# A change to a kernel

A Trainium2 kernel in Tile for eight cores. Each change is traced through the code before it is run; then its result is given, and at the end why.

## The inputs

From the reference program:

~~~python
kernel_name = 'mk_prb_d1_jaxref_r4_463ead'
~~~

The reference program's inputs, by name, type and shape, before any split over the cores:

~~~text
L0_attn_q: bfloat16 [8, 512, 256]
L0_attn_k: bfloat16 [1, 1024, 256]
L0_attn_v: bfloat16 [1, 1024, 256]
L0_attn_scale_factor: bfloat16 [1]
L0_attn_dropout_p: bfloat16 [1]
L0_ffn_Wfc_s: bfloat16 [256, 1024]
L0_ffn_bfc_s: bfloat16 [1024]
L0_ffn_Wproj_s: bfloat16 [1024, 256]
L0_ffn_bproj_s: bfloat16 [256]
L0_ffn_Wr: bfloat16 [256, 8]
L0_ffn_Wfc: bfloat16 [8, 256, 1024]
L0_ffn_bfc: bfloat16 [8, 1024]
L0_ffn_Wproj: bfloat16 [8, 1024, 256]
L0_ffn_bproj: bfloat16 [8, 256]
~~~

## The kernel

This version passes the check below.

~~~python
import concourse.bass as bass
from concourse import mybir
from concourse.libnrt import PhysicalAddress, get_dma_mask_from_physical, logical_to_physical_core_id
from concourse.masks import make_identity
BF = mybir.dt.bfloat16
F32 = mybir.dt.float32
I32 = mybir.dt.int32
U32 = mybir.dt.uint32
ACT = mybir.ActivationFunctionType
ALU = mybir.AluOpType
AX = mybir.AxisListType
P, T, D, S, HID, NE = 128, 4, 256, 1024, 1024, 8
NH = HID // P
ROWS = 512
CBS = (40, 40, 40, 28, 20, 12, 8, 0)
CB = max(CBS)
C = P + CB
OV = ROWS - P
BOOST = (16384.0, 8192.0)
SYNC = mybir.DependencyInfo(mybir.DependencyClass.Sync, mybir.DependencyReason.DATA)
def input_shard_spec():
    return {"L0_attn_q": (("core_a", "core_b", "hbm"), None, None)}
def kernel(tc, ins, outs):
    nc = tc.nc
    out = outs[0]
    q, k, v = ins["L0_attn_q"], ins["L0_attn_k"], ins["L0_attn_v"]
    xs = nc.dram_tensor("xs_disp", [NE * ROWS, D], BF)
    ys = nc.dram_tensor("ys_disp", [NE * ROWS, D], BF)
    xsv = xs[:, :].rearrange("(g r) d -> g r d", g=NE // 2)
    ysv = ys[:, :].rearrange("(g r) d -> g r d", g=NE // 2)
    def rows_a(v, g):
        return v[g, 0:2 * P].rearrange("(r s) d -> r s d", s=2)
    def rows_b(v, g):
        return v[g, 2 * P:2 * P + 2 * CBS[2 * g]]
    with (
        tc.sbuf_pool(name="cst", bufs=1) as cst,
        tc.sbuf_pool(name="wk", bufs=2) as wk,
        tc.psum_pool(name="ps", bufs=2) as ps,
    ):
        def bank(shape, dt, name, tag):
            return ps.tile(shape, dt, name=name, tag=tag)
        def after(dma, inst):
            tc.add_manual_dep(dma.ins, inst.ins.name, SYNC, reason="keeps the DMA queues short while rows are dispatched")
        with tc.manual_schedule():
            x = cst.tile([P, T, D], BF, name="x")
            qv = q[0].rearrange("(t p) d -> p t d", p=P)
            nc.sync.dma_start(out=x[:, 0:2, :], in_=qv[:, 0:2, :])
            nc.scalar.dma_start(out=x[:, 2:4, :], in_=qv[:, 2:4, :])
            wr = cst.tile([P, 2, NE], BF, name="wr")
            nc.scalar.dma_start(out=wr[:], in_=ins["L0_ffn_Wr"].rearrange("(c p) e -> p c e", p=P))
            wfs = cst.tile([P, 2, HID], BF, name="wfs")
            nc.sync.dma_start(out=wfs[:], in_=ins["L0_ffn_Wfc_s"].rearrange("(c p) h -> p c h", p=P))
            wf = [cst.tile([P, 2, HID], BF, name=f"wf{e}") for e in range(NE)]
            wp = [cst.tile([P, NH, D], BF, name=f"wp{e}") for e in range(NE)]
            def src(w, e):
                return w[e] if e < 2 else w[bass.ds(at[e], 1)].rearrange("o a b -> (o a) b")
            def load_wf(e):
                return nc.sync.dma_start(out=wf[e][:], in_=src(ins["L0_ffn_Wfc"], e).rearrange("(c p) h -> p c h", p=P))
            def load_wp(e):
                return nc.sync.dma_start(out=wp[e][:], in_=src(ins["L0_ffn_Wproj"], e).rearrange("(h p) d -> p h d", p=P))
            load_wf(0)
            zero = cst.tile([P, 3 * D], BF, name="zero")
            nc.vector.memset(zero[:], 0.0)
            wt = cst.tile([P, 512], BF, name="wt")
            nc.vector.memset(wt[:], 0.0)
            bfr = cst.tile([72, P], BF, name="bfr")
            nc.sync.dma_start(out=bfr[0:64, :], in_=ins["L0_ffn_bfc"].rearrange("e (h p) -> (e h) p", p=P))
            nc.sync.dma_start(out=bfr[64:72, :], in_=ins["L0_ffn_bfc_s"].rearrange("(h p) -> h p", p=P))
            bp9 = cst.tile([P, D], BF, name="bp9")
            nc.gpsimd.memset(bp9[:], 0.0)
            ksb = cst.tile([P, 8, D], BF, name="ksb")
            wps = cst.tile([P, NH, D], BF, name="wps")
            vsb = cst.tile([P, 8, D], BF, name="vsb")
            nc.sync.dma_start(out=wps[:], in_=ins["L0_ffn_Wproj_s"].rearrange("(h p) d -> p h d", p=P))
            nc.sync.dma_start(out=xsv[1:, 0:2 * C].rearrange("g (p i) d -> p g (i d)", i=3),
                              in_=zero[0:2 * C // 3].unsqueeze(1).broadcast_to([2 * C // 3, NE // 2 - 1, 3 * D]))
            nc.sync.dma_start(out=ksb[:], in_=k[0].rearrange("(j p) d -> p j d", p=P))
            load_wp(0)
            load_wf(1)
            load_wp(1)
            ident = cst.tile([P, P], BF, name="ident")
            make_identity(nc, ident[:])
            onesf = cst.tile([1, P], F32, name="onesf")
            nc.vector.memset(onesf[:], 1.0)
            epst = cst.tile([P, 1], F32, name="epst")
            nc.vector.memset(epst[:], 1e-5)
            warm = cst.tile([P, 1], F32, name="warm")
            nc.scalar.activation(warm[:], epst[:], ACT.Sqrt, bias=epst[:])
            ones = cst.tile([P, P], BF, name="ones")
            nc.vector.memset(ones[:], 1.0)
            neg1 = cst.tile([P, P], BF, name="neg1")
            nc.vector.memset(neg1[:], -1.0)
            upper = cst.tile([P, P], BF, name="upper")
            nc.gpsimd.memset(upper[:], 1.0)
            nc.gpsimd.affine_select(out=upper[:], in_=upper[:], pattern=[[1, P]], compare_op=ALU.is_gt,
                                    fill=0.0, base=0, channel_multiplier=-1)
            eio = cst.tile([P, NE], F32, name="eio")
            nc.gpsimd.iota(eio[:], pattern=[[1, NE]], base=0, channel_multiplier=0, allow_small_or_imprecise_dtypes=True)
            ekey = cst.tile([P, NE], F32, name="ekey")
            nc.gpsimd.iota(ekey[:], pattern=[[1, NE]], base=0, channel_multiplier=0, allow_small_or_imprecise_dtypes=True)
            nc.gpsimd.tensor_scalar(out=ekey[:], in0=ekey[:], scalar1=1.0 / 16, scalar2=None, op0=ALU.mult)
            for e in range(2):
                nc.gpsimd.memset(ekey[:, e:e + 1], BOOST[e])
            sio = cst.tile([P, C], BF, name="sio")
            nc.gpsimd.iota(sio[:], pattern=[[1, C]], base=1, channel_multiplier=0, allow_small_or_imprecise_dtypes=True)
            g9 = cst.tile([P, T, P], BF, name="g9")
            nc.gpsimd.memset(g9[:], 0.0)
            nc.gpsimd.memset(g9[:, :, 8:9], 1.0)
            nc.gpsimd.dma_start(out=bp9[0:8, :], in_=ins["L0_ffn_bproj"][:, :])
            nc.gpsimd.dma_start(out=bp9[8:9, :], in_=ins["L0_ffn_bproj_s"][:].unsqueeze(0))
            warm_ps = bank([P, 512], F32, "warm_ps", "s")
            def heat(n):
                for i in range(n):
                    nc.tensor.matmul(warm_ps[:], lhsT=wt[:, 0:P], rhs=wt[:], start=True, stop=True)
            heat(5)
            st = cst.tile([P, T, 6], F32, name="st")
            mv = cst.tile([P, T, 2], F32, name="mv")
            nr = cst.tile([P, T, 2], F32, name="nr")
            for t in range(T + 1):
                if t < T:
                    nc.vector.bn_stats(out=st[:, t, :], in_=x[:, t, :])
                if t > 0:
                    nc.vector.bn_aggr(out=mv[:, t - 1, :], in_=st[:, t - 1, :])
            sd = cst.tile([P, T], F32, name="sd")
            xT = cst.tile([P, T, 2, P], BF, name="xT")
            for g in range(2):
                pt = bank([P, 4, P], BF, "xT_ps", "tr")
                for i in range(4):
                    t, c = 2 * g + i // 2, i % 2
                    nc.tensor.transpose(pt[:, i, :], x[:, t, c * P:(c + 1) * P], ident[:])
                if g:
                    nc.scalar.activation(sd[:], mv[:, :, 1], ACT.Sqrt, bias=epst[:])
                nc.scalar.copy(xT[:, 2 * g:2 * g + 2].rearrange("p t c n -> p (t c) n"), pt[:])
            heat(2)
            rt_ps = bank([P, T + 1, NE], F32, "rt_ps", "y")
            lg_ps, cs_ps = rt_ps[:, 0:T], rt_ps[:, T]
            for c in range(2):
                nc.tensor.matmul(cs_ps, lhsT=neg1[:], rhs=wr[:, c, :], start=(c == 0), stop=(c == 1))
            for t in range(T):
                for c in range(2):
                    nc.tensor.matmul(lg_ps[:, t, :], lhsT=xT[:, t, c, :], rhs=wr[:, c, :], start=(c == 0), stop=(c == 1))
            heat(1)
            nc.scalar.activation(warm[:], epst[:], ACT.Gelu_apprx_tanh)
            mcs = cst.tile([P, T, NE], F32, name="mcs")
            lg = cst.tile([P, T, NE], F32, name="lg")
            nc.vector.reciprocal(nr[:, :, 0], sd[:])
            nc.vector.scalar_tensor_tensor(out=nr[:, :, 1], in0=mv[:, :, 0], scalar=-1.0, in1=nr[:, :, 0],
                                           op0=ALU.mult, op1=ALU.mult)
            xn = [cst.tile([P, D], BF, name=f"xn{t}") for t in range(T)]
            for t in range(T):
                (nc.gpsimd if t == 3 else nc.vector).tensor_scalar(out=xn[t][:], in0=x[:, t, :], scalar1=nr[:, t, 0:1], scalar2=nr[:, t, 1:2],
                                        op0=ALU.mult, op1=ALU.add)
            nc.vector.tensor_tensor(out=mcs[:], in0=mv[:, :, 0:1].broadcast_to([P, T, NE]),
                                    in1=cs_ps.unsqueeze(1).broadcast_to([P, T, NE]), op=ALU.mult)
            nc.vector.tensor_tensor(out=lg[:], in0=lg_ps, in1=mcs[:], op=ALU.add)
            xnT = cst.tile([P, 2, T * P], BF, name="xnT")
            pts = [bank([P, T * P], BF, "xnT_ps", "tr") for c in range(2)]
            for t in range(T):
                for c in range(2):
                    nc.tensor.transpose(pts[c][:, t * P:(t + 1) * P], xn[t][:, c * P:(c + 1) * P], ident[:])
            mx = cst.tile([P, T, 8], F32, name="mx")
            ix = cst.tile([P, T, 8], U32, name="ix")
            nc.vector.tensor_copy(xnT[:, 0, :], pts[0][:])
            nc.scalar.copy(xnT[:, 1, :], pts[1][:])
            for t in range(T):
                nc.vector.max(mx[:, t, :], lg[:, t, :])
            mm = cst.tile([P, T, NE], BF, name="mm")
            nc.vector.tensor_tensor(out=mm[:], in0=lg[:], in1=mx[:, :, 1:2].broadcast_to([P, T, NE]), op=ALU.is_ge)
            bf_ps = bank([P, 72], BF, "bf_ps", "s")
            nc.tensor.transpose(bf_ps[:], bfr[:], ident[0:72, 0:72])
            bfc = cst.tile([P, 72], F32, name="bfc")
            nc.vector.tensor_copy(bfc[:], bf_ps[:])
            for t in range(T):
                nc.vector.max_index(ix[:, t, :], mx[:, t, :], lg[:, t, :])
            ixf = cst.tile([P, T, 2], F32, name="ixf")
            nc.vector.tensor_copy(ixf[:], ix[:, :, 0:2])
            m12 = cst.tile([P, 2, T, NE], F32, name="m12")
            eiob = eio[:].unsqueeze(1).broadcast_to([P, T, NE])
            for j in range(2):
                nc.vector.tensor_tensor(out=m12[:, j], in0=eiob, in1=ixf[:, :, j:j + 1].broadcast_to([P, T, NE]), op=ALU.is_equal)
            gd = cst.tile([P, T], F32, name="gd")
            nc.vector.tensor_tensor(out=gd[:], in0=mx[:, :, 0], in1=mx[:, :, 1], op=ALU.subtract)
            nc.vector.tensor_tensor(out=gd[:], in0=gd[:], in1=nr[:, :, 0], op=ALU.mult)
            kx_ps = bank([P, 16], F32, "kx_ps", "y")
            xt_ps, bc_ps = kx_ps[:, 0:8], kx_ps[:, 8:16]
            for j in range(8):
                nc.tensor.matmul(xt_ps[:, j:j + 1], lhsT=x[0:1, j // 2, (j % 2) * P:(j % 2 + 1) * P], rhs=ones[0:1, 0:1],
                                 start=True, stop=True)
            nc.tensor.matmul(bc_ps, lhsT=onesf[:], rhs=nr[0:1, :, :].rearrange("p t s -> p (t s)"), start=True, stop=True)
            hsh = cst.tile([P, NH, T * P], BF, name="hsh")
            last = [None]
            def shared1(h):
                h_ps = bank([P, T * P], F32, "hsh_ps", "hs"[h % 2])
                for c in range(2):
                    nc.tensor.matmul(h_ps[:], lhsT=wfs[:, c, h * P:(h + 1) * P], rhs=xnT[:, c, :], start=(c == 0), stop=(c == 1))
                last[0] = nc.scalar.activation(hsh[:, h, :], h_ps[:], ACT.Gelu_apprx_tanh, bias=bfc[:, 64 + h:65 + h])
            shared1(0)
            rk_ps = bank([P, T, NE], F32, "rk_ps", "y")
            n_ps = bank([P, NE], F32, "n_ps", "tr")
            for i in range(T):
                nc.tensor.matmul(n_ps[:], lhsT=ones[:], rhs=mm[:, i, :], start=(i == 0), stop=(i == T - 1))
            for t in range(T):
                nc.tensor.matmul(rk_ps[:, t, :], lhsT=upper[:], rhs=mm[:, t, :], start=True, stop=(t == 0))
                for i in range(t):
                    nc.tensor.matmul(rk_ps[:, t, :], lhsT=ones[:], rhs=mm[:, i, :], start=False, stop=(i == t - 1))
            for h in range(1, 4):
                shared1(h)
            key = cst.tile([P, NE], F32, name="key")
            nc.vector.tensor_tensor(out=key[:], in0=n_ps[:], in1=ekey[:], op=ALU.add)
            rkm = cst.tile([P, T, NE], F32, name="rkm")
            nc.vector.scalar_tensor_tensor(out=rkm[:], in0=rk_ps[:, 0:T], scalar=1.0, in1=mm[:], op0=ALU.add, op1=ALU.mult)
            sel = cst.tile([P, T, 2 * C], BF, name="sel")
            def onehot(i):
                t, s = divmod(i, 2)
                nc.vector.tensor_scalar(out=sel[:, t, s * C:(s + 1) * C], in0=sio[:],
                                        scalar1=rkm[:, t, s:s + 1], scalar2=None, op0=ALU.is_equal)
            big = cst.tile([P, NE, NE], F32, name="big")
            nc.vector.tensor_tensor(out=big[:], in0=key[:].unsqueeze(1).broadcast_to([P, NE, NE]),
                                    in1=key[:].unsqueeze(2).broadcast_to([P, NE, NE]), op=ALU.is_gt)
            top = cst.tile([P, 8], F32, name="top")
            order = cst.tile([P, 8], U32, name="order")
            nc.vector.max(top[:], key[:])
            posn = cst.tile([P, NE], I32, name="posn")
            with nc.allow_low_precision(reason="a sum of eight zeros and ones, exact in int32"):
                nc.vector.tensor_reduce(out=posn[:], in_=big[:], axis=AX.X, op=ALU.add)
            nc.vector.max_index(order[:], top[:], key[:])
            region = cst.tile([P, NE], I32, name="region")
            ebase = cst.tile([P, NE], I32, name="ebase")
            nc.vector.tensor_scalar(out=region[:], in0=posn[:], scalar1=1, scalar2=(2 * ROWS).bit_length() - 1,
                                    op0=ALU.arith_shift_right, op1=ALU.arith_shift_left)
            onehot(0)
            nc.vector.scalar_tensor_tensor(out=ebase[:], in0=posn[:], scalar=1, in1=region[:], op0=ALU.bitwise_and, op1=ALU.bitwise_or)
            onehot(1)
            pos = cst.tile([P, T, NE], F32, name="pos")
            nc.vector.scalar_tensor_tensor(out=pos[:], in0=rk_ps[:], scalar=2.0, in1=ebase[:].unsqueeze(1).broadcast_to([P, T, NE]),
                                           op0=ALU.mult, op1=ALU.add)
            onehot(2)
            slf = cst.tile([P, 2, T], F32, name="slf")
            tmp = cst.tile([P, 2, T, NE], F32, name="tmp")
            nc.vector.tensor_tensor(out=tmp[:], in0=m12[:], in1=pos[:].unsqueeze(1).broadcast_to([P, 2, T, NE]), op=ALU.mult)
            onehot(3)
            nc.vector.tensor_reduce(out=slf[:], in_=tmp[:], axis=AX.X, op=ALU.add)
            onehot(4)
            sli = cst.tile([P, 2, T], I32, name="sli")
            nc.vector.tensor_copy(sli[:], slf[:])
            for i in range(5, 8):
                onehot(i)
            scat = []
            flag = cst.tile([P, 2], F32, name="flag")
            sent = []
            for t in range(T):
                for j in range(2):
                    i = nc.gpsimd.indirect_dma_start(out=xs[:, :], out_offset=bass.IndirectOffsetOnAxis(ap=sli[:, j, t:t + 1], axis=0),
                                                     in_=xn[t][:], in_offset=None)
                    for o in scat:
                        tc.declare_no_dep(i.ins, o.ins, reason="distinct slot rows")
                    scat.append(i)
                    if len(scat) in (5, 8):
                        sent.append(nc.gpsimd.memset(flag[:, len(sent):len(sent) + 1], 0.0))
            for h in range(4, 6):
                shared1(h)
            caps = cst.tile([P, NE], F32, name="caps")
            for p in range(NE):
                nc.vector.memset(caps[:, p:p + 1], P + CBS[p] + 0.5 + (BOOST[p] if p < 2 else 0.0))
            gs = cst.tile([P, T, 2], F32, name="gs")
            gt = cst.tile([P, T], F32, name="gt")
            nc.scalar.activation(gt[:], gd[:], ACT.Tanh, scale=0.5)
            for h in range(6, NH):
                shared1(h)
            at = [nc.values_load(order[0:1, p:p + 1], engines=[mybir.EngineType.SP], min_val=0, max_val=NE - 1) if p > 1 else p
                  for p in range(NE)]
            after(load_wf(2), last[0])
            for hf in range(2):
                r = slice(hf * NH // 2, (hf + 1) * NH // 2)
                after(nc.sync.dma_start(out=wp[2][:, r, :], in_=src(ins["L0_ffn_Wproj"], 2).rearrange("(h p) d -> p h d", p=P)[:, r, :]), sent[hf])
            xa = cst.tile([P, NE, D], BF, name="xa")
            xb = cst.tile([2 * CB, NE // 2, D], BF, name="xb")
            def load_xs(g):
                nc.sync.dma_start(out=xa[:, 2 * g:2 * g + 2, :], in_=rows_a(xsv, g))
                nc.sync.dma_start(out=xb[0:2 * CBS[2 * g], g, :], in_=rows_b(xsv, g))
            load_xs(1)
            load_wf(3)
            load_xs(2)
            load_wp(3)
            load_wf(4)
            load_xs(3)
            load_wp(4)
            for e in range(5, NE):
                load_wf(e)
                load_wp(e)
            nc.sync.dma_start(out=vsb[:], in_=v[0].rearrange("(j p) d -> p j d", p=P))
            nc.vector.tensor_scalar(out=gs[:, :, 0], in0=gt[:], scalar1=0.5, scalar2=0.5, op0=ALU.mult, op1=ALU.add)
            nc.vector.tensor_scalar(out=gs[:, :, 1], in0=gt[:], scalar1=-0.5, scalar2=0.5, op0=ALU.mult, op1=ALU.add)
            dg = cst.tile([P, T, 2, P], BF, name="dg")
            gm = cst.tile([P, 2, T, NE], F32, name="gm")
            for j in range(2):
                nc.vector.tensor_tensor(out=gm[:, j], in0=m12[:, j], in1=gs[:, :, j:j + 1].broadcast_to([P, T, NE]), op=ALU.mult)
            nc.vector.tensor_tensor(out=g9[:, :, 0:8], in0=gm[:, 0], in1=gm[:, 1], op=ALU.add)
            ks = cst.tile([P, 8, D], BF, name="ks")
            kT = cst.tile([P, 2, S], BF, name="kT")
            def kscale(j):
                nc.vector.tensor_scalar(out=ks[:, j, :], in0=ksb[:, j, :], scalar1=scl[:, j // 2, j % 2:j % 2 + 1], scalar2=None,
                                        op0=ALU.mult)
            def ktrans(i):
                hf, c = divmod(i, 2)
                pt = bank([P, 512], BF, "kT_ps", "tr")
                for j in range(4):
                    nc.tensor.transpose(pt[:, j * P:(j + 1) * P], ks[:, 4 * hf + j, c * P:(c + 1) * P], ident[:])
                nc.vector.tensor_copy(kT[:, c, hf * 512:(hf + 1) * 512], pt[:])
            att = {}
            def qk(t, hf):
                if hf == 0:
                    att[t] = []
                s_ps = bank([P, 512], F32, "s_ps", "hs"[t % 2])
                for c in range(2):
                    nc.tensor.matmul(s_ps[:], lhsT=xnT[:, c, t * P:(t + 1) * P],
                                     rhs=kT[:, c, hf * 512:(hf + 1) * 512], start=(c == 0), stop=(c == 1))
                att[t].append(s_ps)
            def smax(t):
                nm2 = wk.tile([P, 2], F32, name="nm2")
                for hf in range(2):
                    nc.vector.tensor_reduce(out=nm2[:, hf:hf + 1], in_=att[t][hf][:], axis=AX.X, op=ALU.max, negate=True)
                nmax = wk.tile([P, 1], F32, name="nmax")
                nc.vector.tensor_tensor(out=nmax[:], in0=nm2[:, 0:1], in1=nm2[:, 1:2], op=ALU.min)
                att[t].append(nmax)
            def sexp(t):
                s0, s1, nmax = att[t]
                pr = wk.tile([P, S], BF, name="pr")
                den2 = wk.tile([P, 2], F32, name="den2")
                for hf in range(2):
                    nc.scalar.activation(pr[:, hf * 512:(hf + 1) * 512], (s0, s1)[hf][:], ACT.Exp, bias=nmax[:],
                                         accum_out=den2[:, hf:hf + 1])
                att[t] = (pr, den2)
            def tp(t):
                pr, den2 = att[t]
                pT = []
                for hf in range(2):
                    pT.append(wk.tile([P, 512], BF, name=f"pT{hf}"))
                    pt = bank([P, 512], BF, "pT_ps", ("tr", "y")[hf])
                    for j in range(4):
                        nc.tensor.transpose(pt[:, j * P:(j + 1) * P], pr[:, (4 * hf + j) * P:(4 * hf + j + 1) * P], ident[:])
                    (nc.scalar.copy if (t, hf) in ((1, 0), (3, 1)) else nc.vector.tensor_copy)(pT[hf][:], pt[:])
                rden = wk.tile([P, 1], F32, name="rden")
                nc.vector.tensor_tensor(out=rden[:], in0=den2[:, 0:1], in1=den2[:, 1:2], op=ALU.add)
                nc.vector.reciprocal(rden[:], rden[:])
                att[t] = (pT, rden)
            pre = [cst.tile([P, D], F32, name=f"pre{t}") for t in range(T)]
            base = [cst.tile([P, D], F32, name=f"base{t}") for t in range(T)]
            gs2 = cst.tile([P, T, 2], F32, name="gs2")
            sli2 = cst.tile([P, 2, T], I32, name="sli2")
            def by_expert():
                w = cst.tile([P, T], F32, name="w")
                dif = cst.tile([P, 2, T], F32, name="dif")
                sl2 = cst.tile([P, 2, T], F32, name="sl2")
                at12 = cst.tile([P, 2, T], F32, name="at12")
                nc.vector.tensor_tensor(out=tmp[:], in0=m12[:], in1=posn[:].unsqueeze(1).unsqueeze(1).broadcast_to([P, 2, T, NE]), op=ALU.mult)
                nc.vector.tensor_reduce(out=at12[:], in_=tmp[:], axis=AX.X, op=ALU.add)
                nc.vector.tensor_tensor(out=w[:], in0=at12[:, 0], in1=at12[:, 1], op=ALU.is_gt)
                nc.vector.tensor_tensor(out=dif[:, 0], in0=slf[:, 1], in1=slf[:, 0], op=ALU.subtract)
                nc.vector.tensor_tensor(out=dif[:, 1], in0=gs[:, :, 1], in1=gs[:, :, 0], op=ALU.subtract)
                nc.vector.tensor_tensor(out=dif[:], in0=dif[:], in1=w[:].unsqueeze(1).broadcast_to([P, 2, T]), op=ALU.mult)
                for j in range(2):
                    op = (ALU.add, ALU.subtract)[j]
                    nc.vector.tensor_tensor(out=sl2[:, j], in0=slf[:, j], in1=dif[:, 0], op=op)
                    nc.vector.tensor_tensor(out=gs2[:, :, j], in0=gs[:, :, j], in1=dif[:, 1], op=op)
                nc.vector.tensor_copy(sli2[:], sl2[:])
            def diag(t):
                for j in range(2):
                    nc.vector.tensor_scalar(out=dg[:, t, j, :], in0=ident[:], scalar1=gs2[:, t, j:j + 1], scalar2=None, op0=ALU.mult)
            def pv(t, dst, acc):
                pT, rden = att[t]
                o_ps = bank([P, D], F32, "o_ps", "tr")
                for j in range(8):
                    nc.tensor.matmul(o_ps[:], lhsT=pT[j // 4][:, j % 4 * P:(j % 4 + 1) * P], rhs=vsb[:, j, :], start=(j == 0), stop=(j == 7))
                nc.vector.scalar_tensor_tensor(out=dst[:], in0=o_ps[:], scalar=rden[:], in1=acc, op0=ALU.mult, op1=ALU.add)
            gT = cst.tile([P, T * P], BF, name="gT")
            fps = {}
            def shared2(t, lo=0, hi=NH + 1):
                if lo == 0:
                    fps[t] = bank([P, D], F32, "f_ps", "y")
                for h in range(lo, hi):
                    if h < NH:
                        a, b = hsh[:, h, t * P:(t + 1) * P], wps[:, h, :]
                    else:
                        a, b = gT[:, t * P:(t + 1) * P], bp9[:]
                    nc.tensor.matmul(fps[t][:], lhsT=a, rhs=b, start=(h == 0), stop=(h == NH))
                if hi == NH + 1:
                    nc.vector.tensor_tensor(out=base[t][:], in0=fps[t][:], in1=x[:, t, :], op=ALU.add)
            def addrows(t):
                fps[t] = bank([P, D], F32, "f_ps", "yhsh"[t])
                for j in range(2):
                    nc.tensor.matmul(fps[t][:], lhsT=dg[:, t, j, :], rhs=gat[t][j][:], start=(j == 0), stop=(j == 1))
            def dispatch0():
                xe[0] = wk.tile([P, 2, 2 * C], BF, name="xe")
                for c in range(2):
                    pt = bank([P, 2 * C], F32, "xd_ps", "tr")
                    for t in range(T):
                        nc.tensor.matmul(pt[:], lhsT=xn[t][:, c * P:(c + 1) * P], rhs=sel[:, t, :], start=(t == 0), stop=(t == T - 1))
                    (nc.vector.tensor_copy, nc.scalar.copy)[c](xe[0][:, c, :], pt[:])
            xe, hs, yt, yps, y_of = {}, {}, {}, {}, {}
            dispatch0()
            bc = cst.tile([P, T, 2], F32, name="bc")
            nc.vector.tensor_copy(bc[:].rearrange("p t s -> p (t s)"), bc_ps)
            scl = cst.tile([P, T, 2], F32, name="scl")
            nc.vector.tensor_tensor(out=scl[:], in0=xt_ps.rearrange("p (t c) -> p t c", c=2),
                                    in1=bc[:, :, 0:1].broadcast_to([P, T, 2]), op=ALU.mult)
            nc.vector.tensor_tensor(out=scl[:], in0=scl[:], in1=bc[:, :, 1:2].broadcast_to([P, T, 2]), op=ALU.add)
            gT_ps = bank([P, T * P], BF, "gT_ps", "y")
            for t in range(T):
                nc.tensor.transpose(gT_ps[:, t * P:(t + 1) * P], g9[:, t, :], ident[:])
            nc.vector.tensor_copy(gT[:], gT_ps[:])
            def xpose(g):
                pt = bank([P, 2, 2 * C], BF, "xe_ps", "tr")
                cb = CBS[2 * g]
                for c in range(2):
                    for s in range(2):
                        nc.tensor.transpose(pt[:, c, s * P:(s + 1) * P], xa[:, 2 * g + s, c * P:(c + 1) * P], ident[:])
                    nc.tensor.transpose(pt[:, c, 2 * P:2 * P + 2 * cb], xb[0:2 * cb, g, c * P:(c + 1) * P], ident[0:2 * cb, 0:2 * cb])
                xe[g] = wk.tile([P, 2, 2 * C], BF, name="xe")
                xv = xe[g][:].rearrange("p c (s n) -> p c s n", s=2)
                for s in range(2):
                    nc.vector.tensor_copy(xv[:, :, s, 0:P], pt[:, :, s * P:(s + 1) * P])
                    m = CBS[2 * g + s]
                    if m:
                        nc.vector.tensor_copy(xv[:, :, s, P:P + m], pt[:, :, 2 * P:2 * P + 2 * m].rearrange("p c (r s) -> p c r s", s=2)[:, :, :, s])
            bfq = cst.tile([P, NE - 2, NH], F32, name="bfq")
            def bias_order():
                oq = cst.tile([P, NE - 2, NE], F32, name="oq")
                nc.vector.tensor_tensor(out=oq[:], in0=posn[:].unsqueeze(1).broadcast_to([P, NE - 2, NE]),
                                        in1=eio[:, 2:].unsqueeze(2).broadcast_to([P, NE - 2, NE]), op=ALU.is_equal)
                bq = cst.tile([P, NE - 2, NH, NE], F32, name="bq")
                nc.vector.tensor_tensor(out=bq[:], in0=bfc[:, 0:64].rearrange("p (e h) -> p h e", h=NH).unsqueeze(1).broadcast_to([P, NE - 2, NH, NE]),
                                        in1=oq[:].unsqueeze(2).broadcast_to([P, NE - 2, NH, NE]), op=ALU.mult)
                nc.vector.tensor_reduce(out=bfq[:], in_=bq[:], axis=AX.X, op=ALU.add)
            def mm1(e, h):
                g, s = divmod(e, 2)
                if h == 0:
                    hs[e] = wk.tile([P, NH, C], BF, name="hs")
                h_ps = bank([P, C], F32, "h_ps", ("h", "tr" if e == NE - 1 else "s")[h // 2 % 2])
                m = P + CBS[e]
                for c in range(2):
                    nc.tensor.matmul(h_ps[:, 0:m], lhsT=wf[e][:, c, h * P:(h + 1) * P], rhs=xe[g][:, c, s * C:s * C + m],
                                     start=(c == 0), stop=(c == 1))
                nc.scalar.activation(hs[e][:, h, 0:m], h_ps[:, 0:m], ACT.Gelu_apprx_tanh,
                                     bias=bfc[:, e * 8 + h:e * 8 + h + 1] if e < 2 else bfq[:, e - 2, h:h + 1])
            plan = [(range(0, 6), ()), (range(6, 12), ()), (range(12, 16), ()),
                    ((), (0, 1)), ((), (2, 3)), ((), (4, 5)), ((), (6,)), ((), (7,))]
            plan_6 = [((), ()), ((), ()), (range(16), ()), ((), range(8)), ((), ()), ((), ()), ((), ()), ((), ())]
            plan_last = [((), (0, 1)), ((), (2, 3)), ((), (4,)), ((), (5,)), ((), (6,)), ((), (7,)), ((), ()), ((), ())]
            gat = [[cst.tile([P, D], BF, name=f"gat{t}{j}") for j in range(2)] for t in range(T)]
            early = []
            def gather(t, j):
                return nc.gpsimd.indirect_dma_start(out=gat[t][j][:], out_offset=None, in_=ys[:, :],
                                                    in_offset=bass.IndirectOffsetOnAxis(ap=sli2[:, j, t:t + 1], axis=0))
            def store(dst, src):
                i = nc.sync.dma_start(out=dst, in_=src)
                for o in early:
                    tc.declare_no_dep(i.ins, o.ins, reason="rows of other experts")
            def mm2(e, i):
                g, s = divmod(e, 2)
                m, mg = CBS[e], CBS[2 * g]
                alone = g == NE // 2 - 1
                if i == 0:
                    yps[e] = [None, None]
                    if m and (s == 0 or alone):
                        yt[g] = wk.tile([P, 2, 2 * CB], BF, name="yt")
                        if CBS[2 * g + 1] < mg and not alone:
                            nc.gpsimd.memset(yt[g][:], 0.0)
                b, a = {NE - 1: plan_last, NE - 2: plan_6}.get(e, plan)[i]
                if b and yps[e][0] is None:
                    yps[e][0] = bank([P, 2, CB], F32, "yb_ps", "y")
                if a and yps[e][1] is None:
                    yps[e][1] = bank([P, D], F32, "ya_ps", "y")
                for n in b:
                    c, h = divmod(n, NH)
                    nc.tensor.matmul(yps[e][0][:, c, 0:m], lhsT=wp[e][:, h, c * P:(c + 1) * P], rhs=hs[e][:, h, P:P + m],
                                     start=(h == 0), stop=(h == NH - 1))
                for h in a:
                    nc.tensor.matmul(yps[e][1][:], lhsT=hs[e][:, h, 0:P], rhs=wp[e][:, h, :], start=(h == 0), stop=(h == NH - 1))
                if b and b[-1] == 15 and alone:
                    nc.vector.tensor_copy(yt[g][:, :, 0:m], yps[e][0][:, :, 0:m])
                elif b and b[-1] == 15:
                    nc.vector.tensor_copy(yt[g][:, :, 0:2 * m].rearrange("p c (r s) -> p c r s", s=2)[:, :, :, s], yps[e][0][:, :, 0:m])
                if 7 in a:
                    ya = wk.tile([P, D], BF, name="ya", bufs=8)
                    nc.vector.tensor_copy(ya[:], yps[e][1][:])
                    store(rows_a(ysv, g)[:, s, :], ya[:])
                if i == (3 if e == NE - 2 else 6) and m and (s or alone):
                    n = m if alone else 2 * mg
                    yr_ps = bank([n, D], BF, "yr_ps", "tr")
                    for c in range(2):
                        nc.tensor.transpose(yr_ps[:, c * P:(c + 1) * P], yt[g][:, c, 0:n], ident[:])
                    yb = wk.tile([2 * CB, D], BF, name="yb", bufs=4)
                    nc.vector.tensor_copy(yb[0:n], yr_ps[:])
                    dst = rows_b(ysv, g)
                    if alone:
                        dst = dst.rearrange("(r s) d -> r s d", s=2)[:, s, :]
                    store(dst, yb[0:n])
            novi = cst.tile([P, 1], I32, name="novi")
            late = cst.tile([P, 8], U32, name="late")
            def overflow(n):
                oio = cst.tile([P, OV], F32, name="oio")
                nc.gpsimd.iota(oio[:], pattern=[[1, OV]], base=P + 1, channel_multiplier=0, allow_small_or_imprecise_dtypes=True)
                yov = ys[:, :].rearrange("(g r s) d -> g s r d", s=2, r=ROWS)
                with tc.For_i(0, n) as i:
                    p = nc.values_load(late[0:1, bass.ds(i, 1)], min_val=0, max_val=NE - 1)
                    e = nc.values_load(order[0:1, bass.ds(p, 1)], min_val=0, max_val=NE - 1)
                    wfo = wk.tile([P, 2, HID], BF, name="wfo", bufs=1)
                    nc.sync.dma_start(out=wfo[:], in_=ins["L0_ffn_Wfc"][bass.ds(e, 1)].rearrange("o (c p) h -> p (o c) h", p=P))
                    wpo = wk.tile([P, NH, D], BF, name="wpo", bufs=1)
                    nc.sync.dma_start(out=wpo[:], in_=ins["L0_ffn_Wproj"][bass.ds(e, 1)].rearrange("o (h p) d -> p (o h) d", p=P))
                    bo = wk.tile([P, NH], F32, name="bo", bufs=1)
                    nc.vector.tensor_copy(bo[:], bfc[:, bass.ds(e * 8, NH)])
                    ro = wk.tile([P, T, 1], F32, name="ro", bufs=1)
                    nc.vector.tensor_copy(ro[:], rkm[:, :, bass.ds(e, 1)])
                    so = wk.tile([P, T, OV], BF, name="so", bufs=1)
                    for t in range(T):
                        nc.vector.tensor_scalar(out=so[:, t, :], in0=oio[:], scalar1=ro[:, t, :], scalar2=None, op0=ALU.is_equal)
                    xo = wk.tile([P, 2, OV], BF, name="xo", bufs=1)
                    for c in range(2):
                        pt = bank([P, OV], F32, "xo_ps", "tr")
                        for t in range(T):
                            nc.tensor.matmul(pt[:], lhsT=xn[t][:, c * P:(c + 1) * P], rhs=so[:, t, :], start=(t == 0), stop=(t == T - 1))
                        nc.vector.tensor_copy(xo[:, c, :], pt[:])
                    ho = wk.tile([P, NH, OV], BF, name="ho", bufs=1)
                    for h in range(NH):
                        h_ps = bank([P, OV], F32, "ho_ps", "hs"[h % 2])
                        for c in range(2):
                            nc.tensor.matmul(h_ps[:], lhsT=wfo[:, c, h * P:(h + 1) * P], rhs=xo[:, c, :], start=(c == 0), stop=(c == 1))
                        nc.scalar.activation(ho[:, h, :], h_ps[:], ACT.Gelu_apprx_tanh, bias=bo[:, h:h + 1])
                    for lo in range(0, OV, P):
                        m = min(P, OV - lo)
                        y_ps = bank([P, D], F32, "yo_ps", "tr")
                        for h in range(NH):
                            nc.tensor.matmul(y_ps[0:m, :], lhsT=ho[:, h, lo:lo + m], rhs=wpo[:, h, :], start=(h == 0), stop=(h == NH - 1))
                        yo = wk.tile([P, D], BF, name="yo")
                        nc.vector.tensor_copy(yo[0:m, :], y_ps[0:m, :])
                        nc.sync.dma_start(out=yov[bass.ds(p // 2, 1), bass.ds(p % 2, 1), P + lo:P + lo + m, :].rearrange("o a r d -> (o a r) d"), in_=yo[0:m, :])
            def overflowing():
                ov = cst.tile([P, 8], F32, name="ov")
                nc.vector.tensor_tensor(out=ov[:], in0=top[:], in1=caps[:], op=ALU.is_gt)
                nov = cst.tile([P, 1], F32, name="nov")
                nc.vector.tensor_reduce(out=nov[:], in_=ov[:], axis=AX.X, op=ALU.add)
                nc.vector.scalar_tensor_tensor(out=ov[:], in0=eio[:], scalar=1.0, in1=ov[:], op0=ALU.add, op1=ALU.mult)
                otop = cst.tile([P, 8], F32, name="otop")
                nc.vector.max(otop[:], ov[:])
                nc.vector.max_index(late[:], otop[:], ov[:])
                nc.vector.tensor_copy(novi[:], nov[:])
            for e in range(NE + 1):
                if e == 0:
                    shared2(0, 0, 2)
                if e == 2:
                    for i in range(3):
                        mm2(1, i)
                for i in range(8):
                    if e < NE:
                        mm1(e, i)
                    if e > 0 and (e != 2 or i > 2):
                        mm2(e - 1, i)
                    if i == 4 and e in (3, 5):
                        xpose((e + 1) // 2)
                    if e == 0:
                        kscale(i)
                        if i > 1:
                            shared2(0, i, i + 1)
                    if e == 1 and i < T:
                        ktrans(i)
                    if e == 1 and i == T:
                        overflowing()
                    if e == 3 and i == 0:
                        by_expert()
                    if e == 4 and i < T:
                        diag(i)
                if e == NE - 1:
                    early += [gather(0, 0), gather(1, 0)]
                if e == 0:
                    shared2(0, NH)
                if e == 1:
                    qk(0, 0)
                    qk(0, 1)
                    smax(0)
                    sexp(0)
                    bias_order()
                    shared2(1)
                    n = nc.values_load(novi[0:1, 0:1], min_val=0, max_val=NE)
                    with tc.If(n > 0):
                        overflow(n)
                    shared2(2)
                    xpose(1)
                    tp(0)
            for t, j in ((0, 1), (1, 1), (2, 0), (2, 1), (3, 0), (3, 1)):
                gather(t, j)
            fin = [cst.tile([P, D], BF, name=f"fin{t}") for t in range(T)]
            every = [cst.tile([P, 8, D], BF, name=f"every{t}") for t in range(T)]
            def finish(t):
                nc.vector.tensor_tensor(out=fin[t][:], in0=pre[t][:], in1=fps[t][:], op=ALU.add)
            qk(1, 0)
            qk(1, 1)
            smax(1)
            sexp(1)
            qk(2, 0)
            qk(2, 1)
            smax(2)
            pv(0, pre[0], base[0][:])
            shared2(3, 0, 4)
            qk(3, 0)
            qk(3, 1)
            smax(3)
            tp(1)
            sexp(2)
            shared2(3, 4)
            pv(1, pre[1], base[1][:])
            addrows(0)
            finish(0)
            tp(2)
            sexp(3)
            addrows(1)
            finish(1)
            pv(2, pre[2], base[2][:])
            tp(3)
            addrows(2)
            finish(2)
            addrows(3)
            nc.vector.tensor_tensor(out=pre[3][:], in0=fps[3][:], in1=base[3][:], op=ALU.add)
            pv(3, fin[3], pre[3][:])
        ov = out.rearrange("r (t p) d -> t p r d", p=P)
        with tc.collective(replica_groups=[list(range(8))], shared_outs=[e[:] for e in every], sems=T) as cc:
            for arm in tc.SwitchCoreId([mybir.EngineType.Pool, mybir.EngineType.SP], n=128):
                me = arm.logical % 8
                if me:
                    tgt = logical_to_physical_core_id(arm.logical - me, arm.node_id_4)
                    pa = PhysicalAddress.from_phys(tgt, node_id=arm.node_id_4)
                    mask = get_dma_mask_from_physical(int(arm) % 128, tgt)
                    for t in range(T):
                        cc.remote_dma(every[t][:, me, :], fin[t][:], remote_sem=cc.sems[t], pid=pa.pnc,
                                      routing_id=pa.rid, dma_engine_mask=mask)
                else:
                    cc.wait_entry_barrier(synchronizes=[e[:] for e in every])
                    src = [logical_to_physical_core_id(arm.logical + s, arm.node_id_4) for s in range(1, 8)]
                    inc = sum(bin(get_dma_mask_from_physical(s, int(arm) % 128)).count("1") for s in src)
                    for t in range(T):
                        nc.sync.dma_start(out=ov[t][:, 0, :], in_=fin[t][:])
                        cc.wait_inc(cc.sems[t], inc, acquire=[every[t][:]])
                        nc.sync.dma_start(out=ov[t][:, 1:8, :], in_=every[t][:, 1:8, :])
~~~

## The check

Each version is built for the chip and then run in the instruction-level simulator with its race detector on. The run must end, and the outputs must be finite and agree with the reference within bounds. A version can fail by a data race, a semaphore race, a deadlock, NaN or inf, wrong values, a read of memory that it has not written, or a refusal by the build. The simulator fills memory that was never written with NaN and refuses most reads of bytes that still belong to an earlier tile. Tile gives a tile its slot at its first write; tiles of one tag take their slots in the order in which the code first writes them, while other ready work may be reordered; a deadlock over slots is found when the kernel is built.

## Change 1, to the kernel above

~~~diff
--- before.py
+++ after.py
@@ -58,14 +58,14 @@
                 return nc.sync.dma_start(out=wf[e][:], in_=src(ins["L0_ffn_Wfc"], e).rearrange("(c p) h -> p c h", p=P))
             def load_wp(e):
                 return nc.sync.dma_start(out=wp[e][:], in_=src(ins["L0_ffn_Wproj"], e).rearrange("(h p) d -> p h d", p=P))
+            bfr = cst.tile([72, P], BF, name="bfr")
+            nc.sync.dma_start(out=bfr[0:64, :], in_=ins["L0_ffn_bfc"].rearrange("e (h p) -> (e h) p", p=P))
+            nc.sync.dma_start(out=bfr[64:72, :], in_=ins["L0_ffn_bfc_s"].rearrange("(h p) -> h p", p=P))
             load_wf(0)
             zero = cst.tile([P, 3 * D], BF, name="zero")
             nc.vector.memset(zero[:], 0.0)
             wt = cst.tile([P, 512], BF, name="wt")
             nc.vector.memset(wt[:], 0.0)
-            bfr = cst.tile([72, P], BF, name="bfr")
-            nc.sync.dma_start(out=bfr[0:64, :], in_=ins["L0_ffn_bfc"].rearrange("e (h p) -> (e h) p", p=P))
-            nc.sync.dma_start(out=bfr[64:72, :], in_=ins["L0_ffn_bfc_s"].rearrange("(h p) -> h p", p=P))
             bp9 = cst.tile([P, D], BF, name="bp9")
             nc.gpsimd.memset(bp9[:], 0.0)
             ksb = cst.tile([P, 8, D], BF, name="ksb")
@@ -104,33 +104,53 @@
             sio = cst.tile([P, C], BF, name="sio")
             nc.gpsimd.iota(sio[:], pattern=[[1, C]], base=1, channel_multiplier=0, allow_small_or_imprecise_dtypes=True)
             g9 = cst.tile([P, T, P], BF, name="g9")
-            nc.gpsimd.memset(g9[:], 0.0)
-            nc.gpsimd.memset(g9[:, :, 8:9], 1.0)
-            nc.gpsimd.dma_start(out=bp9[0:8, :], in_=ins["L0_ffn_bproj"][:, :])
-            nc.gpsimd.dma_start(out=bp9[8:9, :], in_=ins["L0_ffn_bproj_s"][:].unsqueeze(0))
             warm_ps = bank([P, 512], F32, "warm_ps", "s")
             def heat(n):
                 for i in range(n):
                     nc.tensor.matmul(warm_ps[:], lhsT=wt[:, 0:P], rhs=wt[:], start=True, stop=True)
-            heat(5)
+            heat(4)
             st = cst.tile([P, T, 6], F32, name="st")
             mv = cst.tile([P, T, 2], F32, name="mv")
             nr = cst.tile([P, T, 2], F32, name="nr")
-            for t in range(T + 1):
-                if t < T:
-                    nc.vector.bn_stats(out=st[:, t, :], in_=x[:, t, :])
-                if t > 0:
-                    nc.vector.bn_aggr(out=mv[:, t - 1, :], in_=st[:, t - 1, :])
+            xn = [cst.tile([P, D], BF, name=f"xn{t}") for t in range(T)]
+            def stats(t):
+                nc.vector.bn_stats(out=st[:, t, :], in_=x[:, t, :])
+            def aggr(t):
+                nc.vector.bn_aggr(out=mv[:, t, :], in_=st[:, t, :])
             sd = cst.tile([P, T], F32, name="sd")
+            def std(r):
+                nc.scalar.activation(sd[:, r], mv[:, r, 1], ACT.Sqrt, bias=epst[:])
+            def rstd(r):
+                nc.vector.reciprocal(nr[:, r, 0], sd[:, r])
+            def shift(r):
+                nc.vector.scalar_tensor_tensor(out=nr[:, r, 1], in0=mv[:, r, 0], scalar=-1.0, in1=nr[:, r, 0],
+                                               op0=ALU.mult, op1=ALU.mult)
+            def norm(t):
+                (nc.gpsimd if t == 3 else nc.vector).tensor_scalar(out=xn[t][:], in0=x[:, t, :], scalar1=nr[:, t, 0:1],
+                                                                   scalar2=nr[:, t, 1:2], op0=ALU.mult, op1=ALU.add)
+            stats(0)
+            stats(1)
+            aggr(0)
+            aggr(1)
             xT = cst.tile([P, T, 2, P], BF, name="xT")
             for g in range(2):
                 pt = bank([P, 4, P], BF, "xT_ps", "tr")
                 for i in range(4):
                     t, c = 2 * g + i // 2, i % 2
                     nc.tensor.transpose(pt[:, i, :], x[:, t, c * P:(c + 1) * P], ident[:])
-                if g:
-                    nc.scalar.activation(sd[:], mv[:, :, 1], ACT.Sqrt, bias=epst[:])
                 nc.scalar.copy(xT[:, 2 * g:2 * g + 2].rearrange("p t c n -> p (t c) n"), pt[:])
+                std(slice(2 * g, 2 * g + 2))
+                if g == 0:
+                    stats(2)
+                    stats(3)
+                    rstd(slice(0, 2))
+                    aggr(2)
+                    shift(slice(0, 2))
+                    aggr(3)
+                    norm(0)
+                    norm(1)
+            rstd(slice(2, 4))
+            shift(slice(2, 4))
             heat(2)
             rt_ps = bank([P, T + 1, NE], F32, "rt_ps", "y")
             lg_ps, cs_ps = rt_ps[:, 0:T], rt_ps[:, T]
@@ -139,17 +159,15 @@
             for t in range(T):
                 for c in range(2):
                     nc.tensor.matmul(lg_ps[:, t, :], lhsT=xT[:, t, c, :], rhs=wr[:, c, :], start=(c == 0), stop=(c == 1))
-            heat(1)
             nc.scalar.activation(warm[:], epst[:], ACT.Gelu_apprx_tanh)
+            norm(2)
+            norm(3)
+            nc.gpsimd.memset(g9[:], 0.0)
+            nc.gpsimd.memset(g9[:, :, 8:9], 1.0)
+            nc.gpsimd.dma_start(out=bp9[0:8, :], in_=ins["L0_ffn_bproj"][:, :])
+            nc.gpsimd.dma_start(out=bp9[8:9, :], in_=ins["L0_ffn_bproj_s"][:].unsqueeze(0))
             mcs = cst.tile([P, T, NE], F32, name="mcs")
             lg = cst.tile([P, T, NE], F32, name="lg")
-            nc.vector.reciprocal(nr[:, :, 0], sd[:])
-            nc.vector.scalar_tensor_tensor(out=nr[:, :, 1], in0=mv[:, :, 0], scalar=-1.0, in1=nr[:, :, 0],
-                                           op0=ALU.mult, op1=ALU.mult)
-            xn = [cst.tile([P, D], BF, name=f"xn{t}") for t in range(T)]
-            for t in range(T):
-                (nc.gpsimd if t == 3 else nc.vector).tensor_scalar(out=xn[t][:], in0=x[:, t, :], scalar1=nr[:, t, 0:1], scalar2=nr[:, t, 1:2],
-                                        op0=ALU.mult, op1=ALU.add)
             nc.vector.tensor_tensor(out=mcs[:], in0=mv[:, :, 0:1].broadcast_to([P, T, NE]),
                                     in1=cs_ps.unsqueeze(1).broadcast_to([P, T, NE]), op=ALU.mult)
             nc.vector.tensor_tensor(out=lg[:], in0=lg_ps, in1=mcs[:], op=ALU.add)
@@ -166,10 +184,7 @@
                 nc.vector.max(mx[:, t, :], lg[:, t, :])
             mm = cst.tile([P, T, NE], BF, name="mm")
             nc.vector.tensor_tensor(out=mm[:], in0=lg[:], in1=mx[:, :, 1:2].broadcast_to([P, T, NE]), op=ALU.is_ge)
-            bf_ps = bank([P, 72], BF, "bf_ps", "s")
-            nc.tensor.transpose(bf_ps[:], bfr[:], ident[0:72, 0:72])
             bfc = cst.tile([P, 72], F32, name="bfc")
-            nc.vector.tensor_copy(bfc[:], bf_ps[:])
             for t in range(T):
                 nc.vector.max_index(ix[:, t, :], mx[:, t, :], lg[:, t, :])
             ixf = cst.tile([P, T, 2], F32, name="ixf")
@@ -181,12 +196,6 @@
             gd = cst.tile([P, T], F32, name="gd")
             nc.vector.tensor_tensor(out=gd[:], in0=mx[:, :, 0], in1=mx[:, :, 1], op=ALU.subtract)
             nc.vector.tensor_tensor(out=gd[:], in0=gd[:], in1=nr[:, :, 0], op=ALU.mult)
-            kx_ps = bank([P, 16], F32, "kx_ps", "y")
-            xt_ps, bc_ps = kx_ps[:, 0:8], kx_ps[:, 8:16]
-            for j in range(8):
-                nc.tensor.matmul(xt_ps[:, j:j + 1], lhsT=x[0:1, j // 2, (j % 2) * P:(j % 2 + 1) * P], rhs=ones[0:1, 0:1],
-                                 start=True, stop=True)
-            nc.tensor.matmul(bc_ps, lhsT=onesf[:], rhs=nr[0:1, :, :].rearrange("p t s -> p (t s)"), start=True, stop=True)
             hsh = cst.tile([P, NH, T * P], BF, name="hsh")
             last = [None]
             def shared1(h):
@@ -194,6 +203,9 @@
                 for c in range(2):
                     nc.tensor.matmul(h_ps[:], lhsT=wfs[:, c, h * P:(h + 1) * P], rhs=xnT[:, c, :], start=(c == 0), stop=(c == 1))
                 last[0] = nc.scalar.activation(hsh[:, h, :], h_ps[:], ACT.Gelu_apprx_tanh, bias=bfc[:, 64 + h:65 + h])
+            bf_ps = bank([P, 72], BF, "bf_ps", "s")
+            nc.tensor.transpose(bf_ps[:], bfr[:], ident[0:72, 0:72])
+            nc.vector.tensor_copy(bfc[:], bf_ps[:])
             shared1(0)
             rk_ps = bank([P, T, NE], F32, "rk_ps", "y")
             n_ps = bank([P, NE], F32, "n_ps", "tr")
@@ -205,6 +217,12 @@
                     nc.tensor.matmul(rk_ps[:, t, :], lhsT=ones[:], rhs=mm[:, i, :], start=False, stop=(i == t - 1))
             for h in range(1, 4):
                 shared1(h)
+            kx_ps = bank([P, 16], F32, "kx_ps", "y")
+            xt_ps, bc_ps = kx_ps[:, 0:8], kx_ps[:, 8:16]
+            for j in range(8):
+                nc.tensor.matmul(xt_ps[:, j:j + 1], lhsT=x[0:1, j // 2, (j % 2) * P:(j % 2 + 1) * P], rhs=ones[0:1, 0:1],
+                                 start=True, stop=True)
+            nc.tensor.matmul(bc_ps, lhsT=onesf[:], rhs=nr[0:1, :, :].rearrange("p t s -> p (t s)"), start=True, stop=True)
             key = cst.tile([P, NE], F32, name="key")
             nc.vector.tensor_tensor(out=key[:], in0=n_ps[:], in1=ekey[:], op=ALU.add)
             rkm = cst.tile([P, T, NE], F32, name="rkm")
~~~

### Trace

1. The diff in order, without judgement.
   - (a) `bfr` and its two sync-queue DMAs move ahead of `load_wf(0)`.
   - (b) The two `g9` memsets and the two `bp9` DMAs leave their place on GpSimd and return after `norm(3)`.
   - (c) `heat(5)` becomes `heat(4)`, and `heat(1)` goes (`warm_ps`, tag `s`).
   - (d) Statistics become helpers. `sd`, `nr` and `mv` are handled as slices 0:2 and 2:4, and `xn` is made earlier.
   - (e) The full-width reciprocal, shift and `xn` loop go, replaced by `rstd`, `shift` and `norm`.
   - (f) The `bf_ps` transpose (tag `s`) and the `bfc` copy move to just before `shared1(0)`.
   - (g) `kx_ps` (tag `y`) and its nine matmuls move after `shared1(3)`, hence after `rk_ps`.

2. Hunk (a). Rows 0:64 and 64:72 of `bfr` are both written by DMA, and the first reader is `nc.tensor.transpose(bf_ps[:], bfr[:], ident[0:72, 0:72])`, traced later. The sources are kernel inputs, and nothing on the sync queue feeds them. The move only delays `load_wf(0)`. All 72 rows read are written.

3. Hunk (b). Could `bp9` rows be cleared after the DMA? `nc.gpsimd.memset(bp9[:], 0.0)` is still traced before both DMAs, so the recorded write-after-write order is memset, then DMA. The first reader is `shared2(0, NH)` at e = 0, much later. For `g9`, the memset to 0 and the memset of column 8 precede `nc.vector.tensor_tensor(out=g9[:, :, 0:8], ...)`, which follows the eight scatters in the text. The transposes of `g9` are later still. Every column 0..127 has a writer. GpSimd now waits at `norm(3)` before these memsets. `norm(3)` needs `nr[:, 3, :]` from `rstd` and `shift` of slice 2:4 on VectorE, and neither needs `g9` or `bp9`. No cycle.

4. Hunk (c). `warm_ps` is only a target of `start=True, stop=True` matmuls and nobody reads it. Its last write is now in `heat(2)`, so its `s` slot frees earlier. `wt` is still set to zero before the first of them. The count bears on clock warmth only.

5. Hunk (d), first trip g = 0. `stats(0)`, `stats(1)`, `aggr(0)` and `aggr(1)` write `st[:, 0:2]` and `mv[:, 0:2, :]`. On ScalarE come the copy of `xT` tiles 0 and 1, then `std(slice(0, 2))`, reading `mv[:, 0:2, 1]` of shape [128, 2] into `sd[:, 0:2]`. `epst` was set before. VectorE then issues `stats(2)`, `stats(3)`, `rstd(slice(0, 2))`, `aggr(2)`, `shift(slice(0, 2))`, `aggr(3)`, `norm(0)`, `norm(1)`. `aggr(2)` reads `st[:, 2, :]`, written by `stats(2)`, and `shift` reads `nr[:, 0:2, 0]`, written by `rstd`. Each producer is traced before its consumer.

6. Is there a same-engine read-after-write without a wait, for example `shift` to `norm(0)`, where a `[P,1]` scalar operand follows its writer? The Trainium skill's VectorE page says the drain does not make that safe without a semaphore. Here the accesses are Tile tiles, whose read-after-write dependencies are recorded and turned into semaphores, and the old code had the same kind of pair. `aggr(3)` sits between `shift` and `norm(0)` as well. Closed by the recorded tile dependency.

7. Second trip g = 1. PE transposes tiles 2 and 3, ScalarE copies, then `std(slice(2, 4))` reads `mv[:, 2:4, 1]`, written by `aggr(2)` and `aggr(3)`, both traced in the g = 0 trip. After the loop `rstd(slice(2, 4))` and `shift(slice(2, 4))` fill `nr[:, 2:4, :]`. Could VectorE and ScalarE wait on each other? ScalarE's `std(0:2)` waits for `aggr(1)`; VectorE's `rstd(0:2)` waits for `std(0:2)`; ScalarE's `std(2:4)` waits for `aggr(3)`, which waits for `rstd(0:2)` by queue order. The chain goes forward and ends.

8. Hunk (e). `sd` columns 0..3 are all written, as are `nr[:, 0..3, 0..1]`. `norm(0)`, `norm(1)` and `norm(2)` run on VectorE and `norm(3)` on GpSimd, with SBUF operands only, so the GpSimd ban on PSUM is not touched. The arithmetic per element is unchanged: reciprocal of the square root, then -mean times it. Both Sqrt activations precede the Gelu warm-up, and the skill's ScalarE page says the compiler back end places a table load before every activation that needs one. `gd` still reads a complete `nr[:, :, 0]`. `xn[t]` is created before `norm` writes it, and the `xnT` transposes come after all four.

9. Hunk (f). The tag `s` sequence is `warm_ps`, `bf_ps`, then `shared1(1)`, `shared1(3)`: the same order as before. `bf_ps` takes the second slot. `shared1(1)` takes the slot of `warm_ps`, whose last write is traced earlier. `shared1(3)` takes the slot of `bf_ps`, freed by the `bfc` copy on VectorE. That copy sits after `gd`, whose inputs are `mx` and `nr`; nothing before it on VectorE needs a `shared1` result. The bias `bfc[:, 64:65]` is read by the Gelu of `shared1(0)` after the copy. No read of unwritten bytes.

10. Hunk (g), tag `y`, two slots. Old order: `rt_ps`, `kx_ps`, `rk_ps`, `gT_ps`, `f_ps`. New order: `rt_ps` (slot 0), `rk_ps` (slot 1), `kx_ps`, `gT_ps`, `f_ps`.
    - `kx_ps` needs slot 0. The readers of `rt_ps` are `mcs` and `lg` on VectorE, before `mx`. Free.
    - `gT_ps` needs the slot of `rk_ps`, read last by `pos` on VectorE, which precedes `onehot(2)`. `pos` waits for `rk_ps` matmuls and `ebase`, never for `gT_ps`.
    - `f_ps` of `shared2(0, 0, 2)` needs the slot of `kx_ps`, whose last reader is the first `scl` op, traced before `gT_ps`.
    
    No instruction waits for a later holder, so no slot deadlock shows.

11. Values in `kx_ps`. Each column 0..7 is one `start=True, stop=True` matmul and `bc_ps` another on columns 8:16. No group stays open, so clearing written-bits harms nothing. The matmuls read `x[0:1]`, `ones`, `onesf` and all of `nr[0:1]`, complete by step 8. The readers `bc` and `scl` come after `dispatch0()`, still after the write. On PE the nine matmuls stand after `shared1(3)`, whose `h` and `s` slots are freed by ScalarE Gelus needing only PE, `bfc` and earlier work.

12. Tag `tr` is still `xT_ps` twice, `xnT_ps` twice, `n_ps`, in unchanged order. The helper names `stats`, `aggr`, `std`, `rstd`, `shift` and `norm` are not reused later. No tile changes size.

13. Forecast. The riskiest new access is `kx_ps` following `rk_ps` in tag `y`; it closes with the `lg` read of `rt_ps` before it and `pos` before `gT_ps`. The next is the sliced `sd`/`nr` chain, closed by `rstd(slice(2, 4))` and `shift(slice(2, 4))` completing all columns. No fault was found, so a pass is expected.

Verdict before the run: it passes the check (chance of passing: 93 in 100).

### Result

The version passed the check.

## Why change 1 passed

A near version read memory that it had not written, or went out of bounds:

~~~text
concourse.bass_interp.WorkerFailure: Worker process crashed during simulation: 1 (exit code 1), 2 (exit code 1), 3 (exit code 1), 4 (exit code 1), 5 (exit code 1), 6 (exit code 1), 7 (exit code 1), 8 (exit code 1)
Worker 1 raised RuntimeError: Attempt to read data for sbuf tensor sd_187 (id: 50) accessed memory that's uninitialized
(The other workers' errors are in this exception's `raised`, and on stderr.)
~~~

From that version to this one:

~~~diff
--- before.py
+++ after.py
@@ -133,14 +133,4 @@
             aggr(0)
             aggr(1)
-            stats(2)
-            stats(3)
-            rstd(slice(0, 2))
-            aggr(2)
-            shift(slice(0, 2))
-            aggr(3)
-            norm(0)
-            norm(1)
-            rstd(slice(2, 4))
-            shift(slice(2, 4))
             xT = cst.tile([P, T, 2, P], BF, name="xT")
             for g in range(2):
@@ -149,6 +139,17 @@
                     t, c = 2 * g + i // 2, i % 2
                     nc.tensor.transpose(pt[:, i, :], x[:, t, c * P:(c + 1) * P], ident[:])
+                nc.scalar.copy(xT[:, 2 * g:2 * g + 2].rearrange("p t c n -> p (t c) n"), pt[:])
                 std(slice(2 * g, 2 * g + 2))
-                nc.scalar.copy(xT[:, 2 * g:2 * g + 2].rearrange("p t c n -> p (t c) n"), pt[:])
+                if g == 0:
+                    stats(2)
+                    stats(3)
+                    rstd(slice(0, 2))
+                    aggr(2)
+                    shift(slice(0, 2))
+                    aggr(3)
+                    norm(0)
+                    norm(1)
+            rstd(slice(2, 4))
+            shift(slice(2, 4))
             heat(2)
             rt_ps = bank([P, T + 1, NE], F32, "rt_ps", "y")
~~~

The change splits one full-width chain into halves: `std` on ScalarE writes `sd[:, r]`, `rstd` on VectorE reads it, and `shift` on VectorE and `norm` on VectorE and GpSimd read the `nr` built from it. It could most easily break on trace order, because Tile records a read's dependency on a write only if that write is traced earlier. In this version `std(slice(2 * g, 2 * g + 2))` stands in the loop before `rstd(slice(0, 2))` under `if g == 0:`, and `rstd(slice(2, 4))` follows the loop, after the g = 1 call has written `sd[:, 2:4]`.

The near version traced `rstd(slice(0, 2))` and `rstd(slice(2, 4))` above the loop, ahead of every `std` call. `nc.vector.reciprocal(nr[:, r, 0], sd[:, r])` then had no earlier writer to wait for, and the message names exactly that tile: `sbuf tensor sd_187` read while uninitialized. It names no instruction, but `rstd` is the only reader of `sd` in the code. Hunk 1 removes the early calls and hunk 2 puts them after their `std`. The swap of the copy with `std` changes no operand.

The rule comes from the code and the message: a read gets its producer only if the producer is written earlier in the program. In the kernel before the change, one `nc.scalar.activation(sd[:], ...)` preceded the one full-width reciprocal.

On a chip. No chip run of this version is shown, and a pass in the simulator leaves that open.

The trace in hindsight. The forecast was right. Steps 5, 7 and 8 decided it: they place `std(slice(0, 2))` before `rstd(slice(0, 2))`, `aggr(3)` before `std(slice(2, 4))`, and find all four columns of `sd` and `nr` written. The near version lacked the first of these, and likewise a `std(slice(2, 4))` before its `rstd(slice(2, 4))`.

Step 9 recounts correctly: with `"hs"[h % 2]`, tag `s` runs `warm_ps`, `bf_ps`, `shared1(1)`, `shared1(3)`, so `shared1(3)` takes the slot of `bf_ps`. Step 11 gives a wrong reason where it says of `shared1(3)` that its "`h` and `s` slots are freed by ScalarE Gelus": `shared1(3)` uses tag `s` alone, and its slot is freed by the `bfc` copy on VectorE, as step 9 says, while `shared1(0)` and `shared1(2)` are the first two holders of tag `h` and wait for no slot. Its conclusion stands, because the `bfc` copy waits for nothing later on PE.

The pass settles, for the simulator, the slot doubt of step 10 and the queue-cycle doubts of steps 3 and 7. No step rested on left-out lines.

To carry over. When a full-width computation is split into slices and interleaved, check for each slice that the call writing it is traced before the call reading it, the last slice included.
